# A change to a kernel

A Trainium2 kernel in raw Bass. Each change is traced through the code before it is run; then its result is given, and at the end why.

## The inputs

The reference program's inputs, by name, type and shape:

~~~text
x: float32 [8, 512, 1024]
ctx_2048: float32 [8, 512, 1024]
g_xattn: float32 [1]
g_ffn: float32 [1]
L0_xattn_time_decay: float32 [1024]
L0_xattn_time_first: float32 [1024]
L0_ffn_conv_w: float32 [1024, 2]
L0_ffn_Wq: float32 [1024, 512]
L0_ffn_Wk: float32 [1024, 512]
L0_ffn_Wv: float32 [1024, 1024]
L0_ffn_Wg: float32 [1024, 1024]
L0_ffn_router_w: float32 [16, 64, 2]
L0_ffn_Wout: float32 [1024, 1024]
~~~

## The kernel

This version passes the check below. Parts that the changes do not touch are left out, as marked.

~~~python
from contextlib import ExitStack
import concourse.bass as bass
from concourse import mybir
F32 = mybir.dt.float32
F16 = mybir.dt.float16
BF16 = mybir.dt.bfloat16
ALU = mybir.AluOpType
ACT = mybir.ActivationFunctionType
AX_X = mybir.AxisListType.X
P = 128
NB = 8
TT = P // NB
SEG = TT + 1
C = 1024
KC = C // P
SQ = 32
CB = C // SQ
BB = SQ // TT
HALF = C // 2
# ... lines 20 to 25 stand in the diff
SHIFT = 40.0
U_MAX = 87.0
TINY = 1e-30
LN_BOUND = float(C) ** 0.5
HEAD_BOUND = float(DV) ** 0.5
# ... lines 31 to 33 left out
UNITS = ("q", "k", "v0", "v1", "g0", "g1", "o0", "o1")
UQ, UK, UV, UG, UO = 0, 1, 2, 4, 6
def flamingo_layer(nc, x, ctxt, g_xattn, g_ffn, decay_cols, first_cols, conv_cols, w_q, w_k, w_v, w_g,
                   router, w_out, identity, causal, cos_rows, sin_rows, count_rows, head_rows, out):
    T = x.shape[1]
    N = T // TT
# ... lines 40 to 42 left out
    with ExitStack() as ctx:
# ... lines 44 to 47 left out
        def sem(name):
            return ctx.enter_context(nc.semaphore(name))
        NU = len(UNITS)
        UW = KC * HALF
# ... lines 52 to 58 left out
        work = big[:, 2 * UW * NU:].bitcast(F32)
        x_ring = sb("x_ring", [P, 3, C])
        vx = sb("vx", [P, C])
        ek = sb("ek", [P, C])
        decay = sb("decay", [P, CB * BB * SEG])
        seg = sb("seg", [P, CB * BB * SEG])
        fa = sb("fa", [P, C])
        fb = sb("fb", [P, C])
        h_hi = sb("h_hi", [P, C], F16)
# ... lines 68 to 85 stand in the diff
        ident = sb("ident", [P, P])
        causal_m = sb("causal_m", [P, P])
        cos2 = sb("cos2", [P, DK])
        sin2 = sb("sin2", [P, DK])
        cnt_c = sb("cnt_c", [P, 1])
        head_m = sb("head_m", [P, HG])
# ... lines 92 to 98 left out
        cw0, cw1 = col(KC), col(KC)
# ... lines 100 to 113 left out
        delta = col(H)
        sgn = col(H)
        pr = col(H)
        coef = col(H)
        ctmp = col(H)
        osum = col(H)
# ... lines 120 to 128 left out
        ps_t = (bank("ps_t0"), bank("ps_t1"))
        ps_g = (bank("ps_g0"), bank("ps_g1"))
        ps_s = (bank("ps_s0"), bank("ps_s1"))
        ps_o = (bank("ps_o0"), bank("ps_o1"))
        s_const, s_w = sem("const_loaded"), [sem(f"weight_loaded{n}") for n in range(NU)]
        s_x, s_vl, s_store = sem("x_loaded"), sem("v_loaded"), sem("out_stored")
        s_max, s_wsum, s_diag, s_row, s_wall, s_wsc, s_whi, s_wlo = (sem(n) for n in
            ("max_done", "wsum_done", "bound_diag", "bound_row", "wbound_all", "wscale_done", "whi_done", "wlo_done"))
        s_router, s_base = sem("router_loaded"), sem("base_done")
        s_ca, s_cv = sem("const_act"), sem("const_dve")
        s_xnp = sem("xn_transposed")
        s_ekt, s_evt, s_yt = sem("ek_transposed"), sem("ev_transposed"), sem("y_transposed")
        s_qp, s_kp, s_vp, s_gp, s_up = sem("q_proj"), sem("k_proj"), sem("v_proj"), sem("g_proj"), sem("out_proj")
        s_qtp, s_ktp, s_gtp = sem("q_transposed"), sem("k_transposed"), sem("gated_transposed")
        s_cump, s_sp, s_op = sem("cum_matmul"), sem("scores_matmul"), sem("o_matmul")
        s_bn1, s_ag1, s_rs1, s_nb1, s_e, s_ev = (sem(n) for n in
            ("bn1", "aggr1", "rstd1", "nbias1", "ek_done", "ev_done"))
        s_fda, s_fdb = sem("first_den"), sem("first_num")
        s_sca, s_scb, s_sva, s_svb = sem("scan_den"), sem("scan_num"), sem("save_den"), sem("save_num")
        s_den, s_num, s_rec, s_y, s_x2 = (sem(n) for n in
            ("den_done", "num_done", "recip_done", "y_done", "x2_done"))
        s_bn2, s_ag2, s_rs2, s_nb2, s_xn = (sem(n) for n in
            ("bn2", "aggr2", "rstd2", "nbias2", "xn_done"))
        s_z, s_z2, s_pre, s_h, s_hhi, s_hlo = (sem(n) for n in
            ("conv_now", "conv_past", "conv_done", "h_done", "h_hi_done", "h_lo_done"))
        s_q, s_k, s_vc = sem("q_copied"), sem("k_copied"), sem("v_copied")
# ... lines 155 to 164 stand in the diff
        s_gthi, s_gtlo = sem("gt_hi"), sem("gt_lo")
        s_sg, s_gm, s_gm2, s_gs, s_us = (sem(n) for n in
            ("silu_g", "gate_max", "gate_max_guard", "gate_scale", "out_scale"))
        s_fin = sem("final_done")
        s_rg, s_y0 = sem("gate_recip"), sem("first_step_state")
# ... lines 170 to 172 left out
        seg_rows = seg[:, :].rearrange("p (s t) -> p s t", t=SEG)
        def cbt(ap):
            return ap.rearrange("p (c b t) -> p c b t", c=CB, b=BB)
        def per_chunk(cols, lo, hi, n):
# ... lines 177 to 182 stand in the diff
            if not isinstance(value, int) or value > 0:
                eng.wait_ge(s, value)
        def opening(i):
            return isinstance(i, int) and i == 0
# ... lines 187 to 196 left out
        def rotate(eng, E, i, half_of_tmp, src, dst, parts, done):
# ... lines 198 to 204 left out
            for s in range(2):
                E.tensor_tensor(t4[:, :, s, :], s4[:, :, 1 - s, :],
                                sin2[:, s * half:(s + 1) * half].rearrange("p (o d) -> p o d", o=1)
                                .to_broadcast([P, H, half]), ALU.mult).then_inc(parts, 1)
            eng.wait_ge(parts, 3 * (i + 1))
            E.tensor_tensor(dst, dst, scratch, ALU.add).then_inc(done, 1)
        @block.sync
        def _(sp):
            def load_x(j, slot):
                sp.dma_start(x_ring[:, slot, :], x[:, bass.ds(j * TT, TT), :]).then_inc(s_x, 16)
            def load_v(j):
                sp.dma_start(vx[:, :], ctxt[:, bass.ds(j * TT, TT), :]).then_inc(s_vl, 16)
            def load_unit(u):
                sp.dma_start(stage_of(u).rearrange("p (k n) -> p k n", k=KC),
                             w_src[u].rearrange("(k p) n -> p k n", p=P)).then_inc(s_w[u], 16)
            load_x(0, 0)
            for dst, src in ((dk, decay_cols), (eu, first_cols), (cw0, conv_cols[0]), (cw1, conv_cols[1]),
                             (ident[:, :], identity), (tg[:, 0:1], g_xattn.to_broadcast([P, 1])),
# ... lines 223 to 232 stand in the diff
                             (x_ring[:, 2, :], router[1:2, :].to_broadcast([P, C]))):
                sp.dma_start(dst, src).then_inc(s_router, 16)
            load_unit(6)
            load_unit(7)
            sp.wait_ge(s_xnp, 2)
# ... lines 238 to 240 left out
            def step(i, slot, main, nxt, nxt2, prev):
                if prev:
                    after(sp, s_fin, 2 * i)
                    sp.dma_start(out[:, bass.ds((i - 1) * TT, TT), :], x_ring[:, (slot + 2) % 3, :])\
                      .then_inc(s_store, 16)
                if nxt2:
                    after(sp, s_store, 16 * i)
                    load_x(i + 2, (slot + 2) % 3)
                    after(sp, s_xnp, 2 * (i + 2))
                    load_v(i + 2)
            pipeline(sp, step)
# ... lines 252 to 266 stand in the diff
            def unit_ready(i, u):
                if opening(i):
                    pe.wait_ge(s_whi, 2 * (u + 1))
                    wait_lo(pe, u)
            def step(i, slot, main, nxt, nxt2, prev):
                n, p = i + 1, i - 1
                if main:
# ... lines 274 to 276 left out
                    project(ps_g[0], h_hi, h_lo, UQ, s_qp, 0)
                if main:
                    after(pe, s_hlo, 2 * (i + 1))
                    project(ps_g[0], h_hi, h_lo, UQ, s_qp, 1)
                    unit_ready(i, UK)
                    after(pe, s_sg, 2 * i)
                    project(ps_g[1], h_hi, h_lo, UK, s_kp, 0)
                if main:
                    project(ps_g[1], h_hi, h_lo, UK, s_kp, 1)
                    if opening(i):
                        bound_row(7)
                        bound_row(8)
                    unit_ready(i, UV)
                    after(pe, s_q, i + 1)
                    project(ps_g[0], h_hi, h_lo, UV, s_vp)
# ... lines 292 to 308 stand in the diff
                    for g in range(2):
                        if main:
                            after(pe, s_vc, 2 * i + g + 1)
                        else:
                            after(pe, s_sg, 2 * p + g + 1)
                        for part in range(2):
                            if g == 0:
                                after(pe, s_gtlo, 2 * p + part + 1)
                            project(ps_g[g], gt_hi, gt_lo, UO + g, s_up, part)
                if main and prev:
                    sign_sums(i)
                if nxt and not main:
                    xn_transposes(n, p, main, prev)
                if main:
                    for g in range(2):
                        unit_ready(i, UG + g)
                        if prev:
# ... lines 326 to 385 stand in the diff
                bound_row(n)
            pipeline(pe, step)
        @block.scalar
        def _(act):
            A = nc.scalar.activation
            act.wait_ge(s_const, 16 * 7)
            A(dk, dk, ACT.Exp).then_inc(s_ca, 1)
            act.wait_ge(s_ca, 1)
            A(dk, dk, ACT.Exp, scale=-1.0).then_inc(s_ca, 1)
            act.wait_ge(s_cv, 10)
            A(eu, eu, ACT.Exp).then_inc(s_ca, 1)
            A(tg, tg, ACT.Tanh).then_inc(s_ca, 1)
            A(delta[:, 0:KC], cw0, ACT.Abs).then_inc(s_ca, 1)
            A(sgn[:, 0:KC], cw1, ACT.Abs).then_inc(s_ca, 1)
            def bound_unit(u):
                act.wait_ge(s_w[u], 16)
                after(act, s_wsum, u)
                A(sink, stage_of(u), ACT.Abs, accum_out=mx[:, u:u + 1]).then_inc(s_wsum, 1)
            def split_unit(u):
# ... lines 405 to 407 left out
                for part in (slice(0, UW // 2), slice(UW // 2, UW)):
                    A(hi_of(u)[:, part], stage_of(u)[:, part], ACT.Copy, scale=sw[:, u:u + 1]).then_inc(s_whi, 1)
            def exp_k(j, slot):
                act.wait_ge(s_nb1, j + 1)
                after(act, s_ekt, 2 * j)
                after(act, s_ev, j)
                for g in range(2):
                    part = slice(g * HALF, (g + 1) * HALF)
                    A(ek[:, part], x_ring[:, slot, part], ACT.Exp, scale=rs1, bias=nb1).then_inc(s_e, 1)
# ... lines 417 to 437 stand in the diff
                        split_unit(5)
                    act.wait_ge(s_qtp, i + 1)
                    A(q_sb, ps_t[0][:, :], ACT.Copy).then_inc(s_qt, 1)
                    act.wait_ge(s_ktp, i + 1)
                    A(k_sb, ps_t[1][:, :], ACT.Copy).then_inc(s_kt, 1)
                if prev:
                    for g in range(2):
                        act.wait_ge(s_gtp, 2 * p + g + 1)
                        act.wait_ge(s_ss, p + 1)
                        A(gt_hi[:, g * HALF:(g + 1) * HALF], ps_o[g][:, :], ACT.Copy).then_inc(s_gthi, 1)
                if main:
                    copy_v(i, 1)
                    if opening(i):
# ... lines 451 to 454 left out
                    A(pr, delta, ACT.Abs).then_inc(s_th, 1)
                    act.wait_ge(s_th, 2 * i + 1)
                    A(pr, pr, ACT.Tanh, scale=0.5).then_inc(s_th, 1)
# ... lines 458 to 477 left out
            def normed_x(n, slot):
                act.wait_ge(s_nb2, n + 1)
                act.wait_ge(s_evt, 2 * (n + 1))
                for g in range(2):
                    part = slice(g * HALF, (g + 1) * HALF)
                    A(vx[:, part], x_ring[:, slot, part], ACT.Identity, scale=rs2, bias=nb2).then_inc(s_xn, 1)
            def silu_h(n):
                act.wait_ge(s_pre, n + 1)
                A(fa[:, :], fa[:, :], ACT.Silu).then_inc(s_h, 1)
# ... lines 487 to 491 left out
            def q_block(i, g):
                after(act, s_sp, 4 * i + g - 1)
# ... lines 494 to 496 left out
                for h in range(HG):
                    last = A(q_blk[g % 2][:, h * P:(h + 1) * P], q_sb[:, g * P:(g + 1) * P], ACT.Copy,
                             scale=head_m[:, h:h + 1])
                last.then_inc(s_qb, 1)
            def silu_gate(i, g):
                act.wait_ge(s_gp, 2 * i + g + 1)
                after(act, s_og, i)
                after(act, s_gm, i)
                A(sg[:, g * HALF:(g + 1) * HALF], ps_g[g][:, :], ACT.Silu,
# ... lines 506 to 513 stand in the diff
                bound_unit(u)
            split_unit(0)
# ... lines 516 to 529 stand in the diff
            V = nc.vector
            U = len(UNITS)
            def spread(n, u):
                if u == U:
                    dve.wait_ge(s_max, 1)
                else:
                    dve.wait_ge(s_wsum, u + 1)
                after(dve, s_row, n - 1)
                V.tensor_scalar(diag[n % 2], ident[:, :], mx[:, u:u + 1], None, ALU.mult).then_inc(s_diag, 1)
            def scale_of(u, top, count):
                dve.wait_ge(s_row, count)
                V.tensor_reduce(mx[:, u:u + 1], ps_s[(count - 1) % 2][:, 0:P], AX_X, ALU.max).then_inc(s_wall, 1)
                dve.wait_ge(s_wall, count)
                V.tensor_scalar(mx[:, u:u + 1], mx[:, u:u + 1], TINY, None, ALU.max).then_inc(s_sm, 1)
                dve.wait_ge(s_sm, 3 * count - 2)
                V.reciprocal(sw[:, u:u + 1], mx[:, u:u + 1]).then_inc(s_sm, 1)
                dve.wait_ge(s_sm, 3 * count - 1)
                V.tensor_scalar(sw[:, u:u + 1], sw[:, u:u + 1], top, None, ALU.mult).then_inc(s_sm, 1)
                dve.wait_ge(s_sm, 3 * count)
            def set_scale(u):
                scale_of(u, W_TOP, u + 2)
                V.tensor_scalar(inv[:, u:u + 1], mx[:, u:u + 1], mx[:, U:U + 1],
                                LN_BOUND / (W_TOP * H_TOP), ALU.mult, ALU.mult).then_inc(s_wsc, 1)
            def lo_unit(u):
                for h, part in enumerate((slice(0, UW // 2), slice(UW // 2, UW))):
                    dve.wait_ge(s_whi, 2 * u + h + 1)
                    after(dve, s_wlo, 2 * u + h)
                    V.scalar_tensor_tensor(lo_of(u)[:, part], stage_of(u)[:, part], sw[:, u:u + 1], hi_of(u)[:, part],
                                           ALU.mult, ALU.subtract).then_inc(s_wlo, 1)
            def norm_stats(j, src, st, mv, s_bn, s_ag):
                after(dve, s_ag, j)
                for g in range(2):
                    last = V.bn_stats(st[:, 6 * g:6 * g + 6], src[:, g * HALF:(g + 1) * HALF])
                last.then_inc(s_bn, 1)
# ... lines 564 to 566 left out
            def recurrence_terms(n, src, carry, saved, turned, dst, first):
                after(dve, saved, n)
                V.tensor_copy(seg_rows[:, :, 0], carry[:, :]).then_inc(turned, 1)
                V.transpose(seg_rows[:, :, 1:SEG], src).then_inc(turned, 1)
                dve.wait_ge(turned, 2 * (n + 1))
                V.tensor_tensor(cbt(dst), seg_rows[:, :, 1:SEG].rearrange("p (c b) t -> p c b t", b=BB),
                                eu.rearrange("p (c o q) -> p c o q", o=1, q=1).to_broadcast([P, CB, BB, TT]),
                                ALU.mult).then_inc(first, 1)
            def scan(n, first, scanned, carry, saved):
                dve.wait_ge(first, n + 1)
                V.tensor_tensor_scan(seg[:, :], decay[:, :], seg[:, :], 0.0, ALU.mult, ALU.add).then_inc(scanned, 1)
                dve.wait_ge(scanned, n + 1)
                V.tensor_copy(carry[:, :], seg_rows[:, :, TT]).then_inc(saved, 1)
                if isinstance(n, int) and n == 0:
                    V.tensor_copy(seg_rows[:, :, 0], seg_rows[:, :, 1]).then_inc(s_y0, 1)
                    dve.wait_ge(s_y0, 1 if carry is carry_b else 2)
            def add_state(dst, done):
                rows = dst.rearrange("p (s t) -> p s t", t=TT)
                V.tensor_tensor(rows, rows, seg_rows[:, :, 0:TT], ALU.add).then_inc(done, 1)
            def step(i, slot, main, nxt, nxt2, prev):
# ... lines 587 to 599 stand in the diff
                    dve.wait_ge(s_sq, p + 1)
                    V.tensor_reduce(ossq, by_head(squares, DV), AX_X, ALU.add).then_inc(s_ss, 1)
                if nxt:
                    denominator_scan(n)
                if prev:
# ... lines 605 to 612 stand in the diff
                        set_scale(6)
                        set_scale(7)
                        lo_unit(4)
                if prev:
                    dve.wait_ge(s_f, p + 1)
                    dve.wait_ge(s_og, p + 1)
                    V.tensor_tensor(o_h, o_h, per_head(fac, 0, H, DV), ALU.mult).then_inc(s_gt, 1)
                if nxt:
                    numerator(n)
                if prev:
                    for g in range(2):
                        dve.wait_ge(s_gthi, 2 * p + g + 1)
                        part = slice(g * HALF, (g + 1) * HALF)
                        V.tensor_tensor(gt_lo[:, part], ps_o[g][:, :], gt_hi[:, part], ALU.subtract)\
                         .then_inc(s_gtlo, 1)
# ... lines 628 to 631 left out
                if nxt:
                    recurrence_output(n, 1)
                if main and opening(i):
                    lo_unit(6)
                    lo_unit(7)
                    for g in range(2):
                        V.tensor_scalar(base[:, g:g + 1], mx[:, UO + g:UO + g + 1], tg[:, 1:2], 1.0 / W_TOP,
                                        ALU.mult, ALU.mult).then_inc(s_base, 1)
                    dve.wait_ge(s_base, 3)
                if main:
                    for g in range(2):
                        dve.wait_ge(s_vr, 2 * i + g + 1)
# ... lines 644 to 652 stand in the diff
                    final(p, 0, (slot + 2) % 3)
                if nxt:
                    output_transpose(n)
# ... lines 656 to 662 stand in the diff
                    dve.wait_ge(s_cum, i + 1)
                    V.tensor_scalar(ctmp, ctmp, cnt_c[:, :], None, ALU.add).then_inc(s_pr, 1)
# ... lines 665 to 695 stand in the diff
                V.scalar_tensor_tensor(x_ring[:, slot, part], ps_g[g][:, :], usc[:, g:g + 1], x_ring[:, slot, part],
                                       ALU.mult, ALU.add).then_inc(s_fin, 1)
            def denominator_terms(n):
# ... lines 699 to 701 left out
                recurrence_terms(n, ek[:, :], carry_b, s_sva, s_ekt, fa[:, :], s_fda)
            def denominator_scan(n):
                scan(n, s_fda, s_sca, carry_b, s_sva)
                add_state(fa[:, :], s_den)
# ... lines 706 to 712 left out
            def recurrence_output(n, g):
                part = slice(g * HALF, (g + 1) * HALF)
                dve.wait_ge(s_den, n + 1)
                V.reciprocal(fa[:, part], fa[:, part]).then_inc(s_rec, 1)
                dve.wait_ge(s_num, n + 1)
                dve.wait_ge(s_rec, 2 * n + g + 1)
                V.tensor_tensor(fb[:, part], fb[:, part], fa[:, part], ALU.mult).then_inc(s_y, 1)
            def output_transpose(n):
                dve.wait_ge(s_y, 2 * (n + 1))
                V.transpose(fa[:, :], fb[:, :]).then_inc(s_yt, 1)
            def residual(n, slot):
                xs = x_ring[:, slot, :]
                dve.wait_ge(s_yt, n + 1)
                V.scalar_tensor_tensor(xs, fa[:, :], tg[:, 0:1], xs, ALU.mult, ALU.add).then_inc(s_x2, 1)
                dve.wait_ge(s_x2, n + 1)
                norm_stats(n, xs, st2, mv2, s_bn2, s_ag2)
# ... lines 729 to 736 stand in the diff
                    dve.wait_ge(s_hhi, 2 * n + g + 1)
                    part = slice(g * HALF, (g + 1) * HALF)
                    V.scalar_tensor_tensor(h_lo[:, part], fa[:, part], sw[:, U:U + 1], h_hi[:, part],
                                           ALU.mult, ALU.subtract).then_inc(s_hlo, 1)
            def conv_products(n, g):
                dve.wait_ge(s_x2, n + 1)
                dve.wait_ge(s_num, n + 1)
                dve.wait_ge(s_xnp, 2 * n + g + 1)
                V.tensor_tensor(fa[:, g * HALF:(g + 1) * HALF].rearrange("p (c n) -> p c n", n=P),
                                ps_t[g][:, :].rearrange("p (c n) -> p c n", n=P),
                                per_chunk(cw1, 4 * g, 4 * g + 4, P), ALU.mult).then_inc(s_z, 1)
# ... lines 748 to 762 stand in the diff
                V.tensor_reduce(gmx, sg, AX_X, ALU.max, apply_absolute_value=True).then_inc(s_gm, 1)
                dve.wait_ge(s_gm, i + 1)
                V.tensor_scalar(gmx, gmx, TINY, None, ALU.max).then_inc(s_gm2, 1)
# ... lines 766 to 769 left out
                V.tensor_scalar(usc, base, gmx, HEAD_BOUND / G_TOP, ALU.mult, ALU.mult).then_inc(s_us, 1)
                dve.wait_ge(s_rg, i + 1)
                V.tensor_scalar(gsc, grc, G_TOP / HEAD_BOUND, None, ALU.mult).then_inc(s_gs, 1)
# ... lines 773 to 788 stand in the diff
            V.memset(carry_b[:, :], 0.0).then_inc(s_cv, 1)
            V.memset(decay[:, :], 0.0).then_inc(s_cv, 1)
            V.memset(ones, 1.0).then_inc(s_cv, 1)
            first_norm(0, 0)
# ... lines 793 to 796 left out
            V.tensor_copy(cbt(decay[:, :])[:, :, :, 1:SEG],
                          dk.rearrange("p (c o q) -> p c o q", o=1, q=1).to_broadcast([P, CB, BB, TT]))\
             .then_inc(s_cv, 1)
            V.tensor_tensor(delta[:, 0:KC], delta[:, 0:KC], sgn[:, 0:KC], ALU.add).then_inc(s_cv, 1)
            dve.wait_ge(s_cv, 12)
            V.tensor_reduce(mx[:, U:U + 1], delta[:, 0:KC], AX_X, ALU.max).then_inc(s_max, 1)
# ... lines 803 to 805 left out
            spread(1, 0)
            denominator_scan(0)
# ... lines 808 to 813 stand in the diff
            set_scale(2)
            spread(4, 3)
            lo_unit(0)
            recurrence_output(0, 1)
# ... lines 818 to 823 stand in the diff
            conv_sum(0)
            spread(5, 4)
            lo_unit(2)
            h_low(0)
            set_scale(4)
# ... lines 829 to 837 stand in the diff
        def _(pool):
            G = nc.gpsimd
            def norm_scale(j, mv, ve, rs, nm, nb, shift, s_ag, s_rs, s_nb):
                pool.wait_ge(s_ag, j + 1)
                G.tensor_tensor(ve, mv[:, 1:2], eps_c[:, 0:1], ALU.add).then_inc(s_rs, 1)
                pool.wait_ge(s_rs, 3 * j + 1)
                G.tensor_tensor(rs, ve, nhalf[:, 0:1], ALU.pow).then_inc(s_rs, 1)
                pool.wait_ge(s_rs, 3 * j + 2)
                after(pool, s_nb, j)
                G.tensor_tensor(nm, mv[:, 0:1], rs, ALU.mult).then_inc(s_rs, 1)
                pool.wait_ge(s_rs, 3 * j + 3)
                G.tensor_tensor(nb, shift, nm, ALU.subtract).then_inc(s_nb, 1)
# ... lines 850 to 853 left out
            def exp_kv(j):
                pool.wait_ge(s_e, 2 * (j + 1))
                pool.wait_ge(s_vl, 16 * (j + 1))
                G.tensor_tensor(vx[:, :], vx[:, :], ek[:, :], ALU.mult).then_inc(s_ev, 1)
            def head_factors(p):
                pool.wait_ge(s_ss, p + 1)
                pool.wait_ge(s_cf, p + 1)
                G.tensor_tensor(ftmp, coef, coef, ALU.mult).then_inc(s_fp, 1)
                pool.wait_ge(s_fp, 6 * p + 1)
                G.tensor_tensor(ftmp, ftmp, ossq, ALU.mult).then_inc(s_fp, 1)
                pool.wait_ge(s_fp, 6 * p + 2)
                G.tensor_tensor(ftmp, ftmp, dv_c, ALU.mult).then_inc(s_fp, 1)
                pool.wait_ge(s_fp, 6 * p + 3)
                G.tensor_tensor(ftmp, ftmp, eps_c, ALU.add).then_inc(s_fp, 1)
                pool.wait_ge(s_fp, 6 * p + 4)
                G.tensor_tensor(fac, ftmp, nhalf, ALU.pow).then_inc(s_fp, 1)
                pool.wait_ge(s_fp, 6 * p + 5)
                G.tensor_tensor(fac, fac, coef, ALU.mult).then_inc(s_fp, 1)
                pool.wait_ge(s_fp, 6 * p + 6)
                pool.wait_ge(s_gs, p + 1)
                G.tensor_tensor(fac, fac, gsc.to_broadcast([P, H]), ALU.mult).then_inc(s_f, 1)
            def step(i, slot, main, nxt, nxt2, prev):
                n, p = i + 1, i - 1
                if prev:
                    pool.wait_ge(s_sq, p + 1)
                    pool.wait_ge(s_sg, 2 * (p + 1))
                    G.tensor_tensor(o_sb, o_sb, sg, ALU.mult).then_inc(s_og, 1)
# ... lines 881 to 902 stand in the diff
                    exp_kv(i + 2)
            pool.wait_ge(s_cv, 9)
            first_scale(0)
            exp_kv(0)
            second_scale(0)
# ... lines 908 to 913 stand in the diff
           "identity", "causal", "cos", "sin", "count", "heads")
def _shape_constants():
    import numpy as np
    f = np.float32
    t, b = np.arange(P) % TT, np.arange(P) // TT
    inv_freq = (f(1.0) / f(10000.0) ** (np.arange(0, DK, 2, dtype=f) / f(DK))).astype(f)
# ... lines 920 to 954 left out
~~~

## The check

Each version is built for the chip and then run in the instruction-level simulator with its race detector on. The run must end, and the outputs must be finite and agree with the reference within bounds. A version can fail by a data race, a semaphore race, a deadlock, NaN or inf, wrong values, a read of memory that it has not written, or a refusal by the build. The simulator fills memory that was never written with NaN and refuses most reads of bytes that still belong to an earlier tile.

## Change 1, to the kernel above

~~~diff
--- before.py
+++ after.py
@@ -20,6 +20,8 @@
 H = 16
 DK = 32
 DV = 64
+BLK = 32
+NBLK = P // BLK
 HG = 4
 NG = H // HG
 EPS = 1e-5
@@ -68,18 +70,22 @@
         h_lo = sb("h_lo", [P, C], F16)
         sg = work[:, 0:C]
         o_sb = work[:, C:2 * C]
-        v2 = work[:, 2 * C:4 * C].rearrange("p (h s d) -> p h s d", h=H, s=2)
+        v = work[:, 2 * C:3 * C]
+        route = work[:, 3 * C:3 * C + HALF // 2].bitcast(BF16)
+        reach = work[:, 3 * C + HALF // 2:3 * C + HALF // 2 + P // 2].bitcast(BF16)
+        fold = work[:, 3 * C + HALF // 2 + P // 2:3 * C + HALF // 2 + P // 2 + BLK]
+        turn = work[:, 3 * C + HALF:4 * C]
         q_sb = work[:, 4 * C:4 * C + HALF]
         k_sb = work[:, 4 * C + HALF:5 * C]
         rot_q = work[:, 5 * C:5 * C + HALF]
         rot_k = work[:, 5 * C + HALF:6 * C]
-        probs = (rot_q, rot_k)
+        probs, same_m = rot_q, rot_k
         g_split = work[:, 6 * C:7 * C].bitcast(F16)
         gt_hi, gt_lo = g_split[:, 0:C], g_split[:, C:2 * C]
         q_blk = (work[:, 6 * C:6 * C + HALF], work[:, 6 * C + HALF:7 * C])
         squares = work[:, 6 * C:7 * C]
         tmp = work[:, 7 * C:8 * C]
-        sink = work[:, 2 * C:4 * C].bitcast(BF16)
+        sink = work[:, 4 * C:6 * C].bitcast(BF16)
         ones = work[:, 6 * C:6 * C + P]
         diag = (work[:, 6 * C + P:6 * C + 2 * P], work[:, 6 * C + 2 * P:6 * C + 3 * P])
         router_d = sb("router_d", [P, C])
@@ -155,10 +161,13 @@
         s_r1q, s_r1k, s_rq, s_rk = sem("rot_q_part"), sem("rot_k_part"), sem("rot_q"), sem("rot_k")
         s_qt, s_kt = sem("qt_copied"), sem("kt_copied")
         s_vr, s_dl = sem("v_router"), sem("delta_done")
-        s_sgn, s_sv, s_th, s_pr, s_cum, s_cf = (sem(n) for n in
-            ("sign_done", "signed_v", "tanh_done", "prob_done", "cum_done", "coef_done"))
+        s_sgp, s_sgn, s_th, s_pr, s_cum, s_cf = (sem(n) for n in
+            ("sign_part", "sign_done", "tanh_done", "prob_done", "cum_done", "coef_done"))
         s_sm = sem("dve_small")
-        s_qb, s_p, s_ob, s_o = sem("q_block"), sem("probs_done"), sem("o_part"), sem("o_done")
+        s_qb, s_p, s_route, s_rt, s_same = (sem(n) for n in
+            ("q_block", "probs_done", "route_signs", "route_matmul", "same_route"))
+        s_tcc = sem("tables_copied")
+        s_tc, s_tp = sem("by_time_copied"), sem("by_time_transposed")
         s_os, s_oc, s_sq, s_ss = sem("o_sum"), sem("o_centred"), sem("o_square"), sem("o_var")
         s_os2 = sem("o_mean")
         s_fp, s_f, s_og, s_gt = sem("factor_part"), sem("factor"), sem("o_times_gate"), sem("gated")
@@ -177,6 +186,10 @@
             return cols[:, lo:hi].rearrange("p (c o) -> p c o", o=1).to_broadcast([P, hi - lo, n])
         def per_head(cols, lo, hi, n):
             return cols[:, lo:hi].rearrange("p (h o) -> p h o", o=1).to_broadcast([P, hi - lo, n])
+        def by_time(ap):
+            return ap.rearrange("p (b t) -> p t b", t=TT)
+        def by_batch(ap):
+            return ap.rearrange("p (t b) -> p b t", b=NB)
         def by_head(ap, d):
             return ap.rearrange("p (h d) -> p h d", d=d)
         def after(eng, s, value):
@@ -223,10 +236,12 @@
                              (tg[:, 1:2], g_ffn.to_broadcast([P, 1]))):
                 sp.dma_start(dst, src).then_inc(s_const, 16)
             load_v(0)
-            for u in range(6):
-                load_unit(u)
+            load_unit(0)
+            load_unit(1)
             sp.wait_ge(s_x, 16)
             load_x(1, 1)
+            for u in range(2, 6):
+                load_unit(u)
             for dst, src in ((causal_m[:, :], causal), (cos2[:, :], cos_rows), (sin2[:, :], sin_rows),
                              (cnt_c[:, :], count_rows), (head_m[:, :], head_rows),
                              (router_d[:, :], router[0:1, :].to_broadcast([P, C])),
@@ -252,15 +267,18 @@
             sp.wait_ge(s_store, 16 * N)
         @block.tensor
         def _(pe):
-            def transposes(dst, src, s):
+            def transposes(dst, src, s, columns):
                 for n in range(4):
-                    last = nc.tensor.transpose(dst[:, n * P:(n + 1) * P], src[:, n * P:(n + 1) * P], ident[:, :])
+                    last = nc.tensor.transpose(dst[:, n * P:(n + 1) * P], src[:, n * P:(n + 1) * P], columns)
                 last.then_inc(s, 1)
-            def project(dst, a_hi, a_lo, u, s, part=None):
-                for kc in range(KC) if part is None else range(part * KC // 2, (part + 1) * KC // 2):
+            def project(dst, a_hi, a_lo, u, s, part=None, before_last=None):
+                chunks = range(KC) if part is None else range(part * KC // 2, (part + 1) * KC // 2)
+                for kc in chunks:
                     hi, lo = (a[:, kc * P:(kc + 1) * P] for a in (a_hi, a_lo))
                     nc.tensor.matmul(dst[:, :], hi, hi_of(u)[:, kc * HALF:(kc + 1) * HALF], start=(kc == 0), stop=False)
                     nc.tensor.matmul(dst[:, :], hi, lo_of(u)[:, kc * HALF:(kc + 1) * HALF], start=False, stop=False)
+                    if before_last is not None and kc == chunks[-1]:
+                        before_last()
                     last = nc.tensor.matmul(dst[:, :], lo, hi_of(u)[:, kc * HALF:(kc + 1) * HALF], start=False, stop=(kc == KC - 1))
                 if part != 0:
                     last.then_inc(s, 1)
@@ -292,17 +310,16 @@
                     after(pe, s_rq, i + 1)
                     after(pe, s_z, 2 * (i + 1))
                     after(pe, s_z2, 2 * (i + 1))
-                    transposes(ps_t[0], rot_q, s_qtp)
+                    transposes(ps_t[0], rot_q, s_qtp, ident[:, :])
                     unit_ready(i, UV + 1)
                     after(pe, s_k, i + 1)
                     project(ps_g[1], h_hi, h_lo, UV + 1, s_vp, 0)
                     after(pe, s_rk, i + 1)
-                    transposes(ps_t[1], rot_k, s_ktp)
+                    transposes(ps_t[1], rot_k, s_ktp, ident[:, :])
                 if prev:
                     for g in range(2):
                         after(pe, s_gt, p + 1)
-                        after(pe, s_o, 4 * (p + 1))
-                        transposes(ps_o[g], o_sb[:, g * HALF:(g + 1) * HALF], s_gtp)
+                        transposes(ps_o[g], o_sb[:, g * HALF:(g + 1) * HALF], s_gtp, by_batch(ident[:, :]))
                 if main:
                     project(ps_g[1], h_hi, h_lo, UV + 1, s_vp, 1)
                 if prev:
@@ -326,60 +343,80 @@
                             after(pe, s_fin, 2 * p + g + 1)
                         else:
                             after(pe, s_vc, 2 * i + g + 1)
-                        for part in range(2):
-                            project(ps_g[g], h_hi, h_lo, UG + g, s_gp, part)
-                            if (g, part) == (0, 0):
-                                if prev:
-                                    scores(i, 0)
-                                    scores(i, 1)
-                                else:
-                                    sign_sums(i)
-                            elif (g, part) != (1, 1):
-                                if (g, part) == (0, 1) and not prev:
-                                    scores(i, 0)
-                                    scores(i, 1)
-                                if (g, part) == (0, 1) and nxt:
-                                    xn_transposes(n, p, main, prev)
-                                values(i, g)
-                                scores(i, g + 2)
-                    values(i, 2)
-                    values(i, 3)
+                        project(ps_g[g], h_hi, h_lo, UG + g, s_gp, 0, (lambda: values_ready(i, 0)) if g else None)
+                        if g == 0:
+                            if not prev:
+                                sign_sums(i)
+                            same_route(i)
+                            scores(i, 0)
+                            scores(i, 1)
+                        else:
+                            values(i, 0)
+                        project(ps_g[g], h_hi, h_lo, UG + g, s_gp, 1, (lambda: values_ready(i, 1)) if g else None)
+                        if g == 0:
+                            if nxt:
+                                xn_transposes(n, p, main, prev)
+                            scores(i, 2)
+                            scores(i, 3)
+                    values(i, 1)
                     unit_ready(i, UO + 1)
             def sign_sums(i):
                 after(pe, s_sgn, i + 1)
-                after(pe, s_p, 4 * i)
-                nc.tensor.matmul(ps_s[0][:, 0:H], causal_m[:, :], sgn, start=True, stop=True).then_inc(s_cump, 1)
+                after(pe, s_same, i)
+                nc.tensor.matmul(ps_s[1][:, 0:H], causal_m[:, :], sgn, start=True, stop=True).then_inc(s_cump, 1)
+            def same_route(i):
+                after(pe, s_route, i + 1)
+                after(pe, s_cum, i + 1)
+                nc.tensor.matmul(ps_s[1][:, :], reach, route, start=True, stop=True).then_inc(s_rt, 1)
             def xn_transposes(n, p, main, prev):
                 for g in range(2):
                     after(pe, s_xn, 2 * n + g + 1)
                     if main:
                         after(pe, (s_qt, s_kt)[g], n)
-                    transposes(ps_t[g], vx[:, g * HALF:(g + 1) * HALF], s_xnp)
+                    transposes(ps_t[g], vx[:, g * HALF:(g + 1) * HALF], s_xnp, by_time(ident[:, :]))
             def scores(i, g):
                 after(pe, s_qb, 4 * i + g + 1)
                 after(pe, s_kt, i + 1)
-                after(pe, s_p, 4 * i + g - 1)
                 if g == 0:
-                    after(pe, s_cum, i + 1)
-                nc.tensor.matmul(ps_s[g % 2][:, :], k_sb[:, g * P:(g + 1) * P], q_blk[g % 2],
-                                 start=True, stop=True).then_inc(s_sp, 1)
+                    after(pe, s_p, 2 * i)
+                q_heads = q_blk[g % 2].rearrange("p (h l) -> p h l", h=HG)
+                for n in range(NBLK):
+                    rows = slice(n * BLK, (n + 1) * BLK)
+                    last = nc.tensor.matmul(ps_s[0][rows, g * P:(g + 1) * P],
+                                            k_sb[:, g * P + n * BLK:g * P + (n + 1) * BLK], q_heads[:, :, rows],
+                                            start=True, stop=True)
+                last.then_inc(s_sp, 1)
+            def values_ready(i, g):
+                after(pe, s_p, 2 * i + g + 1)
+                after(pe, s_vc, 2 * i + g + 1)
+                after(pe, s_gtlo, 2 * (i - 1) + g + 1)
+                after(pe, s_gthi, 2 * (i - 1) + g + 1)
             def values(i, g):
-                after(pe, s_p, 4 * i + g + 1)
-                after(pe, s_sv, i + 1)
-                after(pe, s_o, 4 * i + g - 1)
-                if g < 2:
-                    after(pe, s_gtlo, 2 * i)
-                for h in range(HG):
-                    last = nc.tensor.matmul(ps_o[g % 2][:, h * P:(h + 1) * P], probs[g % 2][:, h * P:(h + 1) * P],
-                                            v2[:, g * HG + h, :, :].rearrange("p s d -> p (s d)"),
-                                            start=True, stop=True)
+                for h in range(8 * g, 8 * g + 8):
+                    for n in range(NBLK):
+                        rows = slice(n * BLK, (n + 1) * BLK)
+                        last = nc.tensor.matmul(ps_o[g][rows, (h - 8 * g) * DV:(h - 8 * g + 1) * DV],
+                                                probs[rows, h * BLK:(h + 1) * BLK], v[rows, h * DV:(h + 1) * DV],
+                                                start=True, stop=True)
                 last.then_inc(s_op, 1)
             def bound_row(n):
                 pe.wait_ge(s_diag, n + 1)
                 nc.tensor.matmul(ps_s[n % 2][:, 0:P], ones, diag[n % 2], start=True, stop=True).then_inc(s_row, 1)
+            def rows_by_time(n, src, width, count):
+                pe.wait_ge(s_tc, count)
+                nc.tensor.transpose(ps_t[0][0:width, 0:P], src, ident[:, :]).then_inc(s_tp, 1)
+                pe.wait_ge(s_tc, count + 1)
+                nc.tensor.transpose(ps_t[1][:, 0:width], turn[0:width, 0:P], ident[0:width, 0:width])\
+                  .then_inc(s_tp, 1)
             pe.wait_ge(s_const, 16 * 7)
             pe.wait_ge(s_cv, 9)
-            for n in range(5):
+            for n in range(2):
+                bound_row(n)
+            rows_by_time(0, turn[:, P:P + 2 * DK + 1], 2 * DK + 1, 1)
+            rows_by_time(1, causal_m[:, :], P, 3)
+            pe.wait_ge(s_tc, 5)
+            nc.tensor.transpose(ps_t[0][:, 0:P], causal_m[:, :], ident[:, :]).then_inc(s_tp, 1)
+            for n in range(2, 5):
                 bound_row(n)
             step(-1, 2, False, True, True, False)
             for n in range(5, 7):
@@ -417,21 +454,18 @@
             def step(i, slot, main, nxt, nxt2, prev):
                 n, p = i + 1, i - 1
                 if prev:
-                    after(act, s_oc, p + 1)
+                    after(act, s_oc, 2 * (p + 1))
                     after(act, s_sp, 4 * (p + 1))
                     A(squares, o_sb, ACT.Square).then_inc(s_sq, 1)
                 if main:
                     act.wait_ge(s_qp, i + 1)
                     after(act, s_qb, 4 * i)
                     A(q_sb, ps_g[0][:, :], ACT.Silu, scale=inv[:, UQ:UQ + 1]).then_inc(s_q, 1)
-                    if opening(i):
-                        bound_unit(7)
                     act.wait_ge(s_kp, i + 1)
                     after(act, s_sp, 4 * i)
                     A(k_sb, ps_g[1][:, :], ACT.Copy, scale=inv[:, UK:UK + 1]).then_inc(s_k, 1)
                     if opening(i):
                         split_unit(4)
-                        act.wait_ge(s_wsum, NU)
                 if main:
                     copy_v(i, 0)
                     if opening(i):
@@ -506,8 +540,8 @@
                   scale=inv[:, UG + g:UG + g + 1]).then_inc(s_sg, 1)
             def copy_v(i, g):
                 act.wait_ge(s_vp, 2 * i + g + 1)
-                after(act, s_op, 4 * i)
-                A(v2[:, g * 8:(g + 1) * 8, 0, :], by_head(ps_g[g][:, :], DV), ACT.Copy,
+                after(act, s_op, 2 * i)
+                A(v[:, g * HALF:(g + 1) * HALF], ps_g[g][:, :], ACT.Copy,
                   scale=inv[:, UV + g:UV + g + 1]).then_inc(s_vc, 1)
             exp_k(0, 0)
             for u in range(4):
@@ -516,14 +550,16 @@
             split_unit(1)
             bound_unit(4)
             normed_x(0, 0)
+            exp_k(1, 1)
             split_unit(2)
             silu_h(0)
             split_h(0, 0)
             split_h(0, 1)
             bound_unit(5)
             split_unit(3)
-            exp_k(1, 1)
             bound_unit(6)
+            bound_unit(7)
+            act.wait_ge(s_wsum, NU)
             pipeline(act, step)
         @block.vector
         def _(dve):
@@ -587,13 +623,18 @@
                 n, p = i + 1, i - 1
                 o_h = by_head(o_sb, DV)
                 if prev:
-                    dve.wait_ge(s_o, 4 * (p + 1))
-                    after(dve, s_oc, p)
-                    V.tensor_reduce(osum, o_h, AX_X, ALU.add).then_inc(s_os, 1)
-                    dve.wait_ge(s_os, p + 1)
+                    after(dve, s_oc, 2 * p)
+                    for g in range(2):
+                        dve.wait_ge(s_op, 2 * p + g + 1)
+                        V.tensor_reduce(osum[:, 8 * g:8 * g + 8], by_head(ps_o[g][:, :], DV), AX_X, ALU.add)\
+                         .then_inc(s_os, 1)
+                    dve.wait_ge(s_os, 2 * (p + 1))
                     V.tensor_scalar(osum, osum, 1.0 / DV, None, ALU.mult).then_inc(s_os2, 1)
                     dve.wait_ge(s_os2, p + 1)
-                    V.tensor_tensor(o_h, o_h, per_head(osum, 0, H, DV), ALU.subtract).then_inc(s_oc, 1)
+                    after(dve, s_gtp, 2 * p)
+                    for g in range(2):
+                        V.tensor_tensor(o_h[:, 8 * g:8 * g + 8, :], by_head(ps_o[g][:, :], DV),
+                                        per_head(osum, 8 * g, 8 * g + 8, DV), ALU.subtract).then_inc(s_oc, 1)
                 if nxt:
                     denominator_terms(n)
                 if prev:
@@ -605,8 +646,7 @@
                     gate_scale(p)
                 if main:
                     dve.wait_ge(s_q, i + 1)
-                    after(dve, s_op, 4 * i)
-                    after(dve, s_o, 4 * i)
+                    after(dve, s_op, 2 * i)
                     rotate(dve, V, i, 0, q_sb, rot_q, s_r1q, s_rq)
                     if opening(i):
                         spread(8, 7)
@@ -644,9 +684,9 @@
                         V.tensor_reduce(delta[:, g * 8:(g + 1) * 8], by_head(tmp[:, g * HALF:(g + 1) * HALF], DV),
                                         AX_X, ALU.add).then_inc(s_dl, 1)
                     dve.wait_ge(s_dl, 2 * (i + 1))
-                    after(dve, s_sv, i)
-                    V.tensor_scalar(sgn, delta, 0.0, 2.0, ALU.is_ge, ALU.mult).then_inc(s_ob, 1)
-                    dve.wait_ge(s_ob, 5 * i + 1)
+                    after(dve, s_route, i)
+                    V.tensor_scalar(sgn, delta, 0.0, 2.0, ALU.is_ge, ALU.mult).then_inc(s_sgp, 1)
+                    dve.wait_ge(s_sgp, i + 1)
                     V.tensor_scalar(sgn, sgn, -1.0, None, ALU.add).then_inc(s_sgn, 1)
                 if prev:
                     dve.wait_ge(s_us, p + 1)
@@ -656,7 +696,7 @@
                 if main:
                     dve.wait_ge(s_cump, i + 1)
                     after(dve, s_cf, i)
-                    V.tensor_tensor(ctmp, ps_s[0][:, 0:H], sgn, ALU.mult).then_inc(s_cum, 1)
+                    V.tensor_tensor(ctmp, ps_s[1][:, 0:H], sgn, ALU.mult).then_inc(s_cum, 1)
                 if nxt:
                     residual(n, (slot + 1) % 3)
                 if main:
@@ -665,31 +705,25 @@
                     dve.wait_ge(s_pr, 3 * i + 1)
                     V.reciprocal(ctmp, ctmp).then_inc(s_pr, 1)
                     dve.wait_ge(s_th, 2 * (i + 1))
-                    V.tensor_scalar(pr, pr, 0.5 * DK ** -0.5, 0.5 * DK ** -0.5, ALU.mult, ALU.add).then_inc(s_pr, 1)
+                    V.tensor_scalar(pr, pr, DK ** -0.5, DK ** -0.5, ALU.mult, ALU.add).then_inc(s_pr, 1)
                     dve.wait_ge(s_pr, 3 * (i + 1))
                     V.tensor_tensor(coef, pr, ctmp, ALU.mult).then_inc(s_cf, 1)
                 if prev:
                     final(p, 1, (slot + 2) % 3)
                 if main:
+                    same(i)
                     mask(i, 0)
-                    mask(i, 1)
                 if nxt:
                     conv_products(n, 0)
                     conv_products(n, 1)
                 if nxt:
                     conv_sum(n)
                 if main:
-                    head_out(i, 0)
-                    mask(i, 2)
-                    head_out(i, 1)
-                    mask(i, 3)
+                    mask(i, 1)
                 if nxt2:
                     first_norm(i + 2, (slot + 2) % 3)
                 if nxt:
                     h_low(n)
-                if main:
-                    head_out(i, 2)
-                    head_out(i, 3)
             def final(p, g, slot):
                 part = slice(g * HALF, (g + 1) * HALF)
                 dve.wait_ge(s_up, 2 * p + g + 1)
@@ -729,8 +763,8 @@
             def conv_sum(n):
                 dve.wait_ge(s_z, 2 * (n + 1))
                 dve.wait_ge(s_z2, 2 * (n + 1))
-                now = fa[:, :].rearrange("p (c n) -> p c n", n=P)[:, :, TT:P]
-                past = seg[:, 0:C].rearrange("p (c n) -> p c n", n=P)[:, :, 0:P - TT]
+                now = fa[:, :].rearrange("p (r b) -> p r b", b=NB)[:, :, 1:NB]
+                past = seg[:, 0:C].rearrange("p (r b) -> p r b", b=NB)[:, :, 0:NB - 1]
                 V.tensor_tensor(now, now, past, ALU.add).then_inc(s_pre, 1)
             def h_low(n):
                 for g in range(2):
@@ -748,15 +782,18 @@
                 V.tensor_tensor(seg[:, g * HALF:(g + 1) * HALF].rearrange("p (c n) -> p c n", n=P),
                                 ps_t[g][:, :].rearrange("p (c n) -> p c n", n=P),
                                 per_chunk(cw0, 4 * g, 4 * g + 4, P), ALU.mult).then_inc(s_z2, 1)
+            def same(i):
+                dve.wait_ge(s_rt, i + 1)
+                dve.wait_ge(s_ktp, i + 1)
+                V.tensor_tensor(by_head(same_m, BLK), by_head(ps_s[1][:, :], BLK), per_head(sgn, 0, H, BLK),
+                                ALU.is_equal).then_inc(s_same, 1)
             def mask(i, g):
-                dve.wait_ge(s_sp, 4 * i + g + 1)
-                after(dve, s_op, 4 * i + g - 1)
-                if g < 2:
-                    dve.wait_ge(s_ktp, i + 1)
-                V.tensor_tensor(probs[g % 2].rearrange("p (h l) -> p h l", h=HG),
-                                ps_s[g % 2][:, :].rearrange("p (h l) -> p h l", h=HG),
-                                causal_m[:, :].rearrange("p (o l) -> p o l", o=1)
-                                .to_broadcast([P, HG, P]), ALU.mult).then_inc(s_p, 1)
+                dve.wait_ge(s_sp, 4 * i + 2 * g + 2)
+                dve.wait_ge(s_same, i + 1)
+                if g == 0:
+                    after(dve, s_op, 2 * i)
+                part = slice(g * 8 * BLK, (g + 1) * 8 * BLK)
+                V.tensor_tensor(probs[:, part], ps_s[0][:, part], same_m[:, part], ALU.mult).then_inc(s_p, 1)
             def gate_scale(i):
                 dve.wait_ge(s_sg, 2 * (i + 1))
                 after(dve, s_us, i)
@@ -773,16 +810,28 @@
             def first_norm(j, slot):
                 dve.wait_ge(s_x, 16 * (j + 1))
                 norm_stats(j, x_ring[:, slot, :], st1, mv1, s_bn1, s_ag1)
-            def head_out(i, g):
-                dve.wait_ge(s_op, 4 * i + g + 1)
-                after(dve, s_gtp, 2 * i)
-                both = ps_o[g % 2][:, :].rearrange("p (h s d) -> p h s d", h=HG, s=2)
-                part = by_head(tmp[:, g * HG * DV:(g + 1) * HG * DV], DV)
-                V.tensor_tensor(part, both[:, :, 1, :], per_head(sgn, g * HG, (g + 1) * HG, DV), ALU.mult)\
-                 .then_inc(s_ob, 1)
-                dve.wait_ge(s_ob, 5 * i + g + 2)
-                V.tensor_tensor(by_head(o_sb[:, g * HG * DV:(g + 1) * HG * DV], DV), both[:, :, 0, :], part,
-                                ALU.add).then_inc(s_o, 1)
+            def tokens_by_time():
+                dve.wait_ge(s_router, 16 * 7)
+                V.tensor_copy(turn[:, P:P + DK], cos2[:, :]).then_inc(s_tcc, 1)
+                V.tensor_copy(turn[:, P + DK:P + 2 * DK], sin2[:, :]).then_inc(s_tcc, 1)
+                V.tensor_copy(turn[:, P + 2 * DK:P + 2 * DK + 1], cnt_c[:, :]).then_inc(s_tc, 1)
+                dve.wait_ge(s_tcc, 2)
+                dve.wait_ge(s_tp, 1)
+                V.tensor_copy(turn[0:2 * DK + 1, 0:P].rearrange("p (t b) -> p t b", b=NB), by_time(ps_t[0][0:2 * DK + 1, 0:P]))\
+                 .then_inc(s_tc, 1)
+                dve.wait_ge(s_tp, 2)
+                V.tensor_copy(cos2[:, :], ps_t[1][:, 0:DK]).then_inc(s_tcc, 1)
+                V.tensor_copy(sin2[:, :], ps_t[1][:, DK:2 * DK]).then_inc(s_tcc, 1)
+                V.tensor_copy(cnt_c[:, :], ps_t[1][:, 2 * DK:2 * DK + 1]).then_inc(s_tc, 1)
+                dve.wait_ge(s_tp, 3)
+                V.tensor_copy(turn[:, 0:P].rearrange("p (t b) -> p t b", b=NB), by_time(ps_t[0][:, 0:P])).then_inc(s_tc, 1)
+                dve.wait_ge(s_tp, 4)
+                V.tensor_copy(causal_m[:, :].rearrange("p (t b) -> p t b", b=NB), by_time(ps_t[1][:, 0:P]))\
+                 .then_inc(s_tc, 1)
+                dve.wait_ge(s_tp, 5)
+                V.tensor_copy(reach, ps_t[0][:, 0:P]).then_inc(s_tc, 1)
+                V.tensor_reduce(fold, ident[:, :].rearrange("p (n l) -> p l n", l=BLK), AX_X, ALU.add)\
+                 .then_inc(s_tc, 1)
             for cols, value in ((nhalf, -0.5), (eps_c, EPS), (dv_c, 1.0 / DV), (shift1, -SHIFT), (shift2, 0.0)):
                 V.memset(cols, value).then_inc(s_cv, 1)
             V.memset(carry_a[:, :], 0.0).then_inc(s_cv, 1)
@@ -808,6 +857,7 @@
             set_scale(0)
             spread(2, 1)
             numerator(0)
+            tokens_by_time()
             set_scale(1)
             spread(3, 2)
             recurrence_output(0, 0)
@@ -818,6 +868,7 @@
             set_scale(3)
             output_transpose(0)
             residual(0, 0)
+            first_norm(1, 1)
             lo_unit(1)
             conv_products(0, 0)
             conv_products(0, 1)
@@ -829,9 +880,7 @@
             lo_unit(3)
             spread(6, 5)
             set_scale(5)
-            dve.wait_ge(s_router, 16 * 7)
             V.tensor_tensor(router_d[:, :], router_d[:, :], x_ring[:, 2, :], ALU.subtract).then_inc(s_base, 1)
-            first_norm(1, 1)
             spread(7, 6)
             pipeline(dve, step)
         @block.gpsimd
@@ -881,22 +930,22 @@
                     head_factors(p)
                 if main:
                     pool.wait_ge(s_k, i + 1)
-                    after(pool, s_op, 4 * i)
-                    after(pool, s_o, 4 * i)
+                    after(pool, s_op, 2 * i)
                     rotate(pool, G, i, 1, k_sb, rot_k, s_r1k, s_rk)
                     pool.wait_ge(s_rk, i + 1)
                     pool.wait_ge(s_rq, i + 1)
                     for g in range(2):
                         pool.wait_ge(s_vc, 2 * i + g + 1)
-                        G.tensor_tensor(by_head(tmp[:, g * HALF:(g + 1) * HALF], DV), v2[:, g * 8:(g + 1) * 8, 0, :],
-                                        by_head(router_d[:, g * HALF:(g + 1) * HALF], DV), ALU.mult)\
-                         .then_inc(s_vr, 1)
+                        part = slice(g * HALF, (g + 1) * HALF)
+                        G.tensor_tensor(tmp[:, part], v[:, part], router_d[:, part], ALU.mult).then_inc(s_vr, 1)
                 if nxt:
                     second_scale(n)
                 if main:
                     pool.wait_ge(s_sgn, i + 1)
-                    G.tensor_tensor(v2[:, :, 1, :], v2[:, :, 0, :], per_head(sgn, 0, H, DV), ALU.mult)\
-                     .then_inc(s_sv, 1)
+                    after(pool, s_rt, i)
+                    G.tensor_tensor(by_head(route, BLK), per_head(sgn, 0, H, BLK),
+                                    fold.rearrange("p (o l) -> p o l", o=1).to_broadcast([P, H, BLK]), ALU.mult)\
+                     .then_inc(s_route, 1)
                 if nxt2:
                     first_scale(i + 2)
                 if nxt2:
@@ -908,6 +957,7 @@
             first_scale(1)
             exp_kv(1)
             pool.wait_ge(s_router, 16 * 7)
+            pool.wait_ge(s_tc, 7)
             pool.wait_ge(s_base, 1)
             pipeline(pool, step)
 _INPUTS = ("x", "ctx_2048", "g_xattn", "g_ffn", "decay", "first", "conv", "wq", "wk", "wv", "wg", "router", "wout",
~~~

### Trace

1. Hunks in diff order.
- Constants: `BLK = 32`, `NBLK = 4`.
- Work map: `v2` becomes `v` (2C:3C). `route`, `reach`, `fold` and `turn` fill 3C:4C. `probs` is `rot_q`, `same_m` is `rot_k`, and `sink` moves to 4C:6C.
- Semaphores: `s_sv`, `s_ob`, `s_o` go. `s_sgp`, `s_route`, `s_rt`, `s_same`, `s_tcc`, `s_tc`, `s_tp` come.
- Views `by_time` and `by_batch`.
- SP: `load_x(1, 1)` moves ahead of units 2 to 5.
- PE: `transposes` takes a permuted identity, and `project` takes `before_last`. All scores go to bank `ps_s[0]`, signs and routes to `ps_s[1]`. Values run as 32x32 blocks into `ps_o[g]`. `rows_by_time` is new.
- ACT: `bound_unit(7)` and `exp_k(1, 1)` move earlier, and `copy_v` writes `v`.
- DVE: means come from `ps_o`. `same`, a two-part `mask` and `tokens_by_time` are new, `head_out` goes, and the convolution shift changes.
- Pool: `route` replaces the signed values, and a wait `s_tc >= 7` is added.

2. Sizes. `route` takes 256 fp32 words = 512 bf16 = H*BLK. `reach` takes 64 words = 128 bf16, and `fold` 32 words. These end at 3C+352, below `turn` at 3C+512. `turn` uses columns 0:193 of 512. `sink` has 2048 words = 4096 bf16 = UW. No overlap, and `work` does not grow.

3. Does the moved `sink` clobber live data? `q_sb`, `k_sb`, `rot_q` and `rot_k` share 4C:6C. All eight bounds now precede the pipeline, and ACT executes `act.wait_ge(s_wsum, NU)` before it. DVE writes `rot_q` only after `s_q`, and Pool writes `rot_k` only after `s_k`. Closed. The lines defining `stage_of` are left out. The passing code, however, wrote `q_sb` before `bound_unit(7)` read its stage, so that stage did not lie on `q_sb`.

4. Setup tables. DVE raises `s_tc` to 1 after copying cos, sin and count. PE transposes 65 columns (`s_tp` 1), and DVE permutes into `turn[0:65, 0:128]` (`s_tc` 2). PE transposes back with `ident[0:65, 0:65]` (`s_tp` 2), and DVE rewrites cos, sin and count (`s_tc` 3). Causal follows: `s_tp` 3, `s_tc` 4, `s_tp` 4, `s_tc` 5, `s_tp` 5, `reach` at 6, `fold` at 7. PE waits 1, 2, 3, 4, 5 in turn, so each reuse of `ps_t` follows its reader. DVE's later table reads are ordered through `s_tp` 5, which PE raises after seeing `s_tc` 5. Pool waits 7, and PE reads `reach` behind `s_route`, hence behind 7. Closed.

5. Setup deadlock? Before `tokens_by_time` DVE needs `s_row` 2, from `bound_row(0)` and `(1)`, both ahead of the transposes on PE. `set_scale(1)` needs row 3, and `spread(2, 1)` precedes the tables. Rows 4 and 5 follow `spread(3, 2)` and `spread(4, 3)`. The early `exp_k(1, 1)` needs `first_scale(1)`, fed by `first_norm(1, 1)` directly after `residual(0, 0)`, with x loaded by SP without a dependence on it. Closed.

6. Is the arithmetic the same? `by_time` gives column t*8+b. The old shift by TT = 16 meant the previous b at equal t; the new `1:NB` against `0:NB - 1` means that too. `reach[k, m]` is `causal[m, k]`. `fold` puts token k at k mod 32, so `ps_s[1][m, h, l]` is the query's sign or 0. This needs causal to be zero across t, which fits blocks of 32 = 4 t by 8 b. Equality with `sgn` gives 1 where the old sum gave 2, and `coef` loses its 0.5. `by_batch` restores the order. ±1 is exact in bf16. Closed.

7. PE waits inside a step. `same_route` needs `s_route`, and Pool runs `second_scale(n)` first, which needs DVE's `residual(n)`. DVE reaches that after `s_cum`, which needs `sign_sums`. No cycle. `values_ready(i, 0)` needs `mask(i, 0)`, whose scores 0 and 1 are already issued. `values_ready(i, 1)` needs `mask(i, 1)`, after `conv_sum`; the transposes feeding it come earlier on PE. The order of `q_block` on ACT is left out; the printed lines show no cycle.

8. Counts. `s_op` rises 2 per step: for i=0 rotate has no wait, for i=1 it waits 2, for i=N-1 it waits 2(N-1). `s_oc` and `s_os` rise 2, and ACT waits 2(p+1). `s_p` rises 2, and `scores(i, 0)` waits 2i. `s_same` rises 1, and `sign_sums` waits i. `v` and `probs` are rewritten only after `s_op` 2i. All agree.

9. Are the matmuls legal? Scores contract 128 rows into 32 output partitions at 0/32/64/96. Values use row tile n and column tile n, with starts on 32-partition boundaries. Each has `start=True` with no open group in its bank. Values of different row tiles share a bank but write different quadrants; the Trainium skill's PSUM page measures the TensorE collision on one bank and quadrant. The printed lines do not settle whether the builder accepts a three-dimensional permuted identity.

10. Bank `ps_s[0]`. Old scores alternated `ps_s[g % 2]` and waited `after(pe, s_p, 4 * i + g - 1)`. Now scores 0 to 3 share `ps_s[0][rows, g * P:(g + 1) * P]`, and only `if g == 0: after(pe, s_p, 2 * i)` waits for a reader. DVE's `mask(i, 0)` starts once `s_sp` is 4i+2 and `s_same` is i+1, reading columns 0:256 of all 128 partitions. What holds `scores(i, 2)`, which writes columns 256:384 of the same bank and quadrants? It waits `s_qb` 4i+3 and `s_kt`. `q_block(i, 2)` waits `s_sp` 4i+1, which PE raises itself.

11. Is there an indirect order? Between `scores(i, 1)` and `scores(i, 2)` stand half a projection and, with a next chunk, `xn_transposes`, which waits `s_xn` and `s_qt`/`s_kt`. `s_xn` comes from ACT after `s_nb2` and `s_evt`; neither follows `mask(i, 0)`. In the last main step even that is absent. In the other direction, `mask(i, 0)` does not wait for score 2 or 3. The bytes are disjoint, but the Trainium skill's PSUM page says any two engines colliding on one bank and quadrant is an error even at disjoint columns, and asks for semaphores by bank. The half projection only makes an overlap in time less likely.

12. Other banks. `ps_s[1]`: `same_route` waits `s_cum`, and the next `sign_sums` waits `s_same`. `ps_o[g]`: values wait `s_gtlo` and `s_gthi`, and transposes wait `s_gt`. Both close.

13. Weighing. Addresses, counts and arithmetic hold on the printed lines. The one open access is DVE's `mask(i, 0)` reading `ps_s[0]` while PE may write scores 2 and 3 into the same bank, from step 0. It fails if the check judges PSUM by bank and order, and may escape if it judges by bytes or actual overlap. A bank conflict is the forecast, with the permuted identity as a smaller risk.

Verdict before the run: it fails with a data race (chance of passing: 45 in 100).

### Result

The version failed with a data race.

~~~text
PsumBankConflict: PSUM bank conflict (core 0): PE WRITE(ps_s0) and the earlier DVE READ(ps_s0) both use PSUM bank 4, partitions 0-31, and nothing orders them: the earlier instruction is DVE instruction #168 and engine PE is only synchronized with DVE instructions through #162.
Prior Instruction I-4152 : DVE TensorTensor wait:S[same_route]>=1 out=[dt.float32@big_set+37888:[[40960, 128], [1, 256]]] in=[dt.float32@ps_s0_set:[[512, 128], [1, 256]], dt.float32@big_set+38400:[[40960, 128], [1, 256]]] op=AluOpType.mult  update:S[probs_done]++1
Current Instruction I-405 :  PE Matmult wait:S[kt_copied]>=1 out=[dt.float32@ps_s0_set+256:[[512, 32], [1, 128]]] in=[dt.float32@big_set+38912:[[40960, 128], [128, 4], [1, 32]], dt.float32@big_set+37632:[[40960, 128], [1, 32]]] start_tensor_calc=True stop_tensor_calc=True tile_size=(128, 32) tile_position=(0, 0) 
~~~

## Trying a fix

Step 10 found this: I-4152 is `mask(0, 0)` reading columns 0:256 of `ps_s0`; I-405 is the first matmul of `scores(0, 2)`, at byte 256 * 4 bank-wide. Scores 2 must wait for `s_p` 2i+1; waiting on PE keeps the mask early.

~~~diff
--- before.py
+++ after.py
@@ -378,6 +378,6 @@
                 after(pe, s_qb, 4 * i + g + 1)
                 after(pe, s_kt, i + 1)
-                if g == 0:
-                    after(pe, s_p, 2 * i)
+                if g % 2 == 0:
+                    after(pe, s_p, 2 * i + g // 2)
                 q_heads = q_blk[g % 2].rearrange("p (h l) -> p h l", h=HG)
                 for n in range(NBLK):
~~~

`scores(i, 2)` now follows `mask(i, 0)`, and `scores(i, 3)` follows it in the PE queue; `mask(i, 1)` already waits for all four. No printed cycle arises: `mask(i, 0)` needs only scores 0 and 1, `s_same` and earlier DVE work, none of which needs scores 2. `s_p` still rises twice per step. The remaining risk is a fault hidden later, in the values blocks, the `by_batch` transposes or the following steps. Chance of passing: 70 in 100.

The patched version passed the check.

The run confirms the order the patch adds between `mask(i, 0)` and scores 2; the patched version was not run on a chip. It cures the fault and gives up the overlap of scores 2 and 3 with that mask. "must wait" is too strong: the mask could instead wait for all four scores. "needs only" omits `after(dve, s_op, 2 * i)`, which counts the previous step's values and closes no cycle.

## Why change 1 failed

The rule is in the message and the Trainium skill's PSUM page: two engines on one bank and quadrant must be ordered, even at disjoint columns. Before the change the groups alternated banks, and for groups 2 and 3 the wait on `s_p` held each write until the mask two groups earlier, that bank's last reader, had finished. By that page an overlap on a chip raises `PSUM_COLLISION` and damages the reads; whether these two overlap in time was not run.

The trace in hindsight. The forecast was right, and steps 10 and 11 decided it: neither a direct wait nor an indirect order held score group 2 behind the mask.

The result settles step 13's doubt whether the check judges by "bytes or actual overlap": the bytes are disjoint and it objected to missing order. The permuted identity that step 9 left open is untouched by the repair, and the patched version passed, so the build accepts it. Step 3 rested partly on the unprinted `stage_of`, and step 7 on the unprinted order of `q_block`; the patched version touches neither and passed.

To carry over. When matmul outputs that alternated between PSUM banks are packed into one bank, check that every write to that bank is ordered, in one direction or the other, against another engine's accesses to the same bank and quadrant, disjoint columns included.
